# A change to a kernel

A Trainium2 kernel in raw Bass. Each change is traced through the code before it is run; then its result is given, and at the end why.

## The inputs

From the reference program:

~~~python
kernel_name = 'mk_adj_resnorm_d1_adj_128_269211'
_drawn_inputs = setup_inputs
def setup_inputs(seed: int = 0):
    np.random.seed(seed)
    _w = jnp.asarray
    def _rec_inputs():
        import jax
        import jax.numpy as jnp
        _gk = jax.random.key(seed)
        x = -9.806e-05 + 1 * jax.random.normal(jax.random.fold_in(_gk, 1), (8192, 128), jnp.float32)
        _a = jax.random.bernoulli(jax.random.fold_in(_gk, 2), 0.00390625, (8192, 8192))
        _a = jnp.logical_or(_a, jnp.eye(8192, dtype=bool))
        _af = _a.astype(jnp.float32)
        _af = _af * jax.random.uniform(jax.random.fold_in(_gk, 3), (8192, 8192), jnp.float32, 0.05, 1)
        adj = _af
        return x, adj
    x, adj = _rec_inputs()
    def _L0_gnn_setup():
        import jax, jax.numpy as jnp
        import numpy as np
        def _lap_mul(A, x):
            d = 1.0 / jnp.sqrt(jnp.sum(A, axis=-1))
            return d[:, None] * (A @ (d[:, None] * x))
        key = jax.random.key(seed)
        k1, k2, k3, k4, k5, k6 = jax.random.split(key, 6)
        N, D_IN, D_OUT = (4096, 128, 128)
        x = jax.random.normal(k1, (N, D_IN), dtype=jnp.float32)
        A = jax.random.uniform(k2, (N, N), dtype=jnp.float32)
        s1 = 1.0 / np.sqrt(D_IN)
        W1 = jax.random.uniform(k3, (D_IN, D_OUT), minval=-s1, maxval=s1, dtype=jnp.float32)
        b1 = jax.random.uniform(k4, (D_OUT,), minval=-s1, maxval=s1, dtype=jnp.float32)
        W2 = jax.random.uniform(k5, (D_IN, D_OUT), minval=-s1, maxval=s1, dtype=jnp.float32)
        b2 = jax.random.uniform(k6, (D_OUT,), minval=-s1, maxval=s1, dtype=jnp.float32)
        return {'x': x, 'A': A, 'W1': W1, 'b1': b1, 'W2': W2, 'b2': b2, 'sigma': 1, 'k': 4}
    _L0_gnn_all = _L0_gnn_setup()
    _L0_gnn_in = {k: v for k, v in _L0_gnn_all.items() if k in ('W1', 'b1', 'W2', 'b2', )}
    del _L0_gnn_all
    return {
        "x": x,
        "adj": adj,
        "L0_gnn_W1": _L0_gnn_in["W1"],
        "L0_gnn_b1": _L0_gnn_in["b1"],
        "L0_gnn_W2": _L0_gnn_in["W2"],
        "L0_gnn_b2": _L0_gnn_in["b2"],
    }
def setup_inputs(seed=0):
    import zlib
    import numpy as np
    out = dict(_drawn_inputs(seed))
    spreads = {}
    factors = {}
    for name, (base, spread) in spreads.items():
        noise = np.random.default_rng([zlib.crc32(name.encode()), seed]).standard_normal(out[name].shape)
        drawn = base * np.exp(spread * noise) if base else spread * noise
        out[name] = jnp.asarray(drawn.astype(out[name].dtype))
    for name, factor in factors.items():
        out[name] = (out[name] * factor).astype(out[name].dtype)
    return out
~~~

## The kernel

This version passes the check below. Parts that the changes do not touch are left out, as marked.

~~~python
import numpy as np
import concourse.bass as bass
from concourse import mybir
from contextlib import ExitStack
F32 = mybir.dt.float32
F32R = mybir.dt.float32r
U32 = mybir.dt.uint32
ALU = mybir.AluOpType
ACT = mybir.ActivationFunctionType
AX = mybir.AxisListType.X
N, D, P = 8192, 128, 128
T = N // P
BC = 512
B = N // BC
TB = BC // P
KNN, TOP = 4, 8
# ... lines 17 to 23 stand in the diff
SLOTS_A, SLOTS_B = 14, 4
SLOTS_2 = 6
# ... lines 26 to 31 stand in the diff
PIECES = GT // PT
RAW, SPLIT = 3, 2
LN_EPS, D2_EPS, SLOPE = 1e-5, 1e-10, 0.1
C_ID, C_WIN = 0, P
# ... lines 36 to 50 left out
def plan_ab():
# ... lines 52 to 62 left out
    for b in range(B):
        on_arrival = [q for q in loads[b] if q < b]
        ahead = sum(q < b - 1 for q in loads[b][:AHEAD + 1])
        late = [] if b == 0 else [(b - 1, b - 1)] + [(r, b - 1) for r in reversed(held(b - 1))]
        products.append([(b, q) for q in on_arrival[:ahead]] + late + [(b, q) for q in on_arrival[ahead:]])
# ... lines 68 to 77 stand in the diff
    closed = {b: max(prod_at[bq] for bq in flat if bq[0] == b) for b in range(B)}
    def left(n):
        b, q = one[n]
# ... lines 81 to 95 left out
    with ctx:
        top_of = {"next": -(-nc.sbuf_base // 64) * 64}
        def sb(name, shape, dt=F32, at=None):
            if at is None:
                at = top_of["next"]
                top_of["next"] += -(-int(np.prod(shape[1:])) * 4 // 64) * 64
            top_of[name] = at
            return nc.alloc_sbuf_tensor_at(name, shape, dt, offset=at)
        def sem(name):
            return ctx.enter_context(nc.semaphore(name))
        R1 = sb("R1", [P, 2 * N])
        R2 = sb("R2", [P, N])
        ring = sb("ring", [P, SLOTS_B, TB, BC])
        zh = sb("zh", [P, N], F32R)
        zl = sb("zl", [P, N], F32R)
        sqn = sb("sqn", [P, 2, BC], F32R)
        sel = sb("sel", [P, SQH, P], F32R)
        zst = sb("zst", [P, 2, 2, P], F32R)
        ident = sb("ident", [P, P])
        w1 = sb("w1", [P, D])
        w2 = sb("w2", [P, D])
        b1r = sb("b1r", [P, D])
        b2r = sb("b2r", [P, D])
# ... lines 119 to 123 left out
        d2s = sb("d2s", [P, T])
        sval_t = sb("sval_t", [P, T * KNN])
        tiny = sb("tiny", [P, 5, GT])
# ... lines 127 to 147 left out
        xgh = sb("xgh", [P, GT, D], F32R, at=over + 2 * SPLIT * PIECE * 4)
        acc = R2[:, 0:HB * BC]
# ... lines 150 to 153 left out
        xg = cut(GT * D).rearrange("p (j d) -> p j d", j=GT)
        flush = cut(BC)
        top = cut(GT * TOP).rearrange("p (j m) -> p j m", j=GT)
        place = cut(GT * TOP).bitcast(U32).rearrange("p (j m) -> p j m", j=GT)
        dist = cut(GT * KNN).rearrange("p (j m) -> p j m", j=GT)
        near = cut(GT * KNN).rearrange("p (j m) -> p j m", j=GT)
        sval = sval_t[:, :].rearrange("p (t m) -> p t m", t=T)
# ... lines 161 to 184 stand in the diff
        PS = ctx.enter_context(nc.psum_tensor("PS", [P, 8, BC], F32))
        gate = sem("gate")
        s_const = sem("s_const")
# ... lines 188 to 209 left out
        dve3 = sem("dve3")
        dve4 = sem("dve4")
        act1 = sem("act1")
        st_ok = sem("st_ok")
        gram = sem("gram")
        copied = sem("copied")
        placed = sem("placed")
        dist_ok = sem("dist_ok")
        near_ok = sem("near_ok")
        act3 = sem("act3")
        r2_ok = sem("r2_ok")
        root2_ok = sem("root2_ok")
# ... lines 222 to 254 stand in the diff
                self.eng, self.own, self.base, self.n = eng, own, base, 0
            def __call__(self, ins):
                self.n += 1
                ins.then_inc(self.own, 1)
                self.eng.wait_ge(self.own, self.base + self.n)
        def hold(eng):
            eng.sem_inc(gate, 1)
        def bcast(ap, n):
            return ap.unsqueeze(len(ap.shape)).to_broadcast(list(ap.shape) + [n])
        def newton(link, r, root, y0, a, y1):
            link(nc.vector.reciprocal(y0, root))
            link(nc.vector.tensor_tensor(a, y0, y0, ALU.mult))
            link(nc.vector.tensor_tensor(a, a, r, ALU.mult))
            link(nc.vector.tensor_scalar(a, a, -0.5, 1.5, ALU.mult, ALU.add))
            link(nc.vector.tensor_tensor(y1, y0, a, ALU.mult))
        blocks2 = list(reversed(range(B)))
        last_quad = {}
# ... lines 272 to 282 stand in the diff
        for k in range(late):
            at_k = (2 * k + 1) * NE // late
            turn[at_k // NE][at_k % NE].append((2, early + k))
        for k in range(early):
            at_k = 2 * NE + ((k + 1) * (GT - 2) * NE - 1) // early
            turn[at_k // NE][at_k % NE].append((1, k))
        @block.sync
        def _(sp):
            sp.dma_start(ident[:, :], consts[:, C_ID:C_ID + P]).then_inc(s_const, 16)
            sp.dma_start(e_raw, consts[:, C_E:C_E + SQH * P]).then_inc(s_const, 16)
            sp.dma_start(window, consts[:, C_WIN:C_WIN + WIN]).then_inc(s_const, 16)
            sp.dma_start(masks[:, :], consts[:, C_MASK:C_MASK + 2]).then_inc(s_const, 16)
            sp.dma_start(w1[:, :], W1).then_inc(s_const, 16)
            sp.dma_start(w2[:, :], W2).then_inc(s_const, 16)
            sp.dma_start(b1r[:, :], b1.partition_broadcast(P)).then_inc(s_const, 16)
            sp.dma_start(b2r[:, :], b2.partition_broadcast(P)).then_inc(s_const, 16)
            for n, (b, q) in enumerate(one + two):
                m = before_of[n]
                if m is not None and m >= n_one:
                    sp.wait_ge(prod2, m - n_one + 1)
                elif m is not None:
                    sp.wait_ge(rows_added, (B - 1) * (m // B) + max(m % B, 1))
                    if one[m] in prod_at:
                        sp.wait_ge(prod1, prod_at[one[m]])
                sp.dma_start(slots_a[slot_of[n]], at[b, q]).then_inc(ld_a[slot_of[n]], 16)
                if n == 1:
                    sp.dma_start(xs, x.rearrange("(t p) d -> p t d", p=P)).then_inc(s_x, 16)
            sp.wait_ge(prod2, len(two))
            sp.wait_ge(y_ok, B)
            sp.dma_start(xg, x[0:GT * P].rearrange("(t p) d -> p t d", p=P)).then_inc(s_xn, 16)
            def group_loads(g, first):
                for k in range(NP):
                    ib, p = k // PIECES, k % PIECES
                    if not first or k >= RAW:
                        sp.wait_ge(rest, g * NP + (k - RAW + 1))
                    half = p % (TB // PT) * PT
                    src = at[ib, bass.ds(g * (GT // TB) + p // (TB // PT), 1), :, half:half + PT, :]
                    sp.dma_start(raw[k % RAW], src.rearrange("o p k c -> p (o k) c")).then_inc(ld_b[k % RAW], 16)
                    if k == RAW - 1:
# ... lines 322 to 349 stand in the diff
            started = [0] * B
            def product(b, q):
                n = load_at[b, q]
                first = started[b] == 0
# ... lines 354 to 424 left out
            def scores(g, j, c, first):
# ... lines 426 to 430 left out
                for h in range(2):
                    cc = 2 * c + h
                    bank = PS[:, 2 * (c % 2) + h]
                    cols = slice(cc * BC, (cc + 1) * BC)
# ... lines 435 to 439 left out
            def piece(g, k):
                ib, p, s = k // PIECES, k % PIECES, k % SPLIT
                bank = PS[:, 4 + ib % 3]
                if p == 0:
                    if not (isinstance(g, int) and g == 0 and ib < 3):
                        pe.wait_ge(flushed, HB * g + ib - 2)
                    if ib == 0:
                        pe.wait_ge(xg_ok, g + 1)
                pe.wait_ge(rounded, NP * g + k + 1)
                for kk in range(PT):
                    t = p * PT + kk
                    pe.matmul(bank, xgh[:, t], ah[:, s, kk], start=p == 0 and kk == 0, stop=False)
                    pe.matmul(bank, xgl[:, t], ah[:, s, kk], start=False, stop=False)
                pe.wait_ge(rest, NP * g + k + 1)
                for kk in range(PT):
                    i = pe.matmul(bank, xgh[:, p * PT + kk], al[:, s, kk], start=False,
                                  stop=p == PIECES - 1 and kk == PT - 1)
                i.then_inc(prodb, 1)
            def group_pe(g):
                for j in range(GT):
                    for c in range(NE):
                        scores(g, j, c, isinstance(g, int) and g == 0)
                        for back, k in turn[j][c]:
                            if not isinstance(g, int) or g >= back:
                                piece(g - back, k)
            pe.wait_ge(sqn_ok, 1)
            for g in (0, 1, 2):
                group_pe(g)
            with pe.Fori(3, G) as g:
# ... lines 469 to 527 stand in the diff
            for b in range(B):
                act.wait_ge(sums_read, b + 1)
                act.activation(tiny[:, 0, 0:TB], rowsum[:, b * TB:(b + 1) * TB], ACT.Sqrt).then_inc(root_ok, 1)
# ... lines 531 to 555 left out
            def s_of_distances(g):
                act.wait_ge(dist_ok, g + 1)
                act.activation(dist, dist, ACT.Sqrt).then_inc(act3, 1)
                act.wait_ge(act3, g + 1)
                act.activation(near, dist, ACT.Exp, scale=-0.5).then_inc(near_ok, 1)
            def root_of_sums(g):
                act.wait_ge(r2_ok, g + 1)
                act.activation(tiny[:, 1], tiny[:, 0], ACT.Sqrt).then_inc(root2_ok, 1)
            def round_piece(g, k):
                turns = (NP // RAW) * g + k // RAW + 1
                n, k = NP * g + k, k % NP
                act.wait_ge(ld_b[k % RAW], 16 * turns)
                if not (isinstance(g, int) and n < SPLIT):
                    act.wait_ge(prodb, n - SPLIT + 1)
                act.activation(ah[:, k % SPLIT], raw[k % RAW], ACT.Copy).then_inc(rounded, 1)
            def flush_unit(g, ib):
                act.wait_ge(prodb, PIECES * (HB * g + ib + 1))
                if not (isinstance(g, int) and g == 0 and ib == 0):
                    act.wait_ge(added, HB * g + ib)
                act.activation(flush, PS[:, 4 + ib % 3], ACT.Copy).then_inc(flushed, 1)
            def group_act(g):
                first = isinstance(g, int) and g == 0
                for j in range(GT):
                    for c in range(NE):
# ... lines 580 to 584 left out
                        act.wait_ge(gram, NE * (GT * g + j) + c + 1)
                        act.activation(score[j % 2][:, c * EC:(c + 1) * EC],
                                       PS[:, 2 * (c % 2):2 * (c % 2) + 2].rearrange("p b c -> p (b c)"),
                                       ACT.Copy).then_inc(copied, 1)
# ... lines 589 to 598 left out
            round_piece(0, 0)
            for g in (1, 2):
                group_act(g)
# ... lines 602 to 642 stand in the diff
                if not (first and j < 2):
                    pool.wait_ge(gram, NE * (GT * g + j - 1))
                    hold(pool)
                t = (GT * g + j) * P
                pool.tensor_copy(zst[:, j % 2, 0], zh[:, bass.ds(t, P)]).then_inc(st_ok, 1)
                pool.tensor_copy(zst[:, j % 2, 1], zl[:, bass.ds(t, P)]).then_inc(st_ok, 1)
            def add_unit(g, ib):
                pool.wait_ge(flushed, HB * g + ib + 1)
                cols = acc[:, ib * BC:(ib + 1) * BC]
                pool.tensor_tensor(cols, cols, flush, ALU.add).then_inc(added, 1)
            def rest_of_piece(g, k):
                n, k = NP * g + k, k % NP
                pool.wait_ge(rounded, n + 1)
                pool.tensor_tensor(al[:, k % SPLIT], raw[k % RAW], ah[:, k % SPLIT].bitcast(F32), ALU.subtract)\
                    .then_inc(rest, 1)
            def group_pool(g):
                first = isinstance(g, int) and g == 0
# ... lines 660 to 675 left out
            rest_of_piece(0, 0)
            for g in (1, 2):
                group_pool(g)
            with pool.Fori(3, G - 1) as g:
# ... lines 680 to 714 stand in the diff
            v.memset(ones[:, :], 1.0).then_inc(dve, 1)
            link.n += 1
            v.wait_ge(s_const, 16 * 8)
            link(v.tensor_copy(sel[:, :, :].rearrange("p k m -> p (k m)"), e_raw))
            v.sem_inc(const_ok, 1)
# ... lines 720 to 730 left out
            def add_tiles(b):
                v.wait_ge(rows_added, (B - 1) * (b + 1))
                link(v.tensor_tensor(half, total[:, 0:2 * BC], total[:, 2 * BC:4 * BC], ALU.add))
                v.tensor_tensor(part, half[:, 0:BC], half[:, BC:2 * BC], ALU.add).then_inc(part_ok, 1)
# ... lines 735 to 737 left out
            def scale_xs(b):
                cols = slice(b * TB, (b + 1) * TB)
# ... lines 740 to 753 left out
            def make_y(pi):
# ... lines 755 to 758 left out
                cols = R2[:, b * BC:(b + 1) * BC]
# ... lines 760 to 776 left out
            def make_zl(pi):
                b = blocks2[pi]
                cols = slice(b * BC, (b + 1) * BC)
# ... lines 780 to 790 left out
            for h in range(2):
                hi = tmp[:, h * BC:(h + 1) * BC]
# ... lines 793 to 798 left out
            def base3(g):
                return K3 * g - (0 if is_first(g) else CHA + CHB)
            def find(g, j):
                before = 0 if is_first(g) else CHA if j == 0 else CHA + CHB
                v.wait_ge(copied, NE * (GT * g + j + 1))
                hold(v)
                v.max(top[:, j], score[j % 2]).then_inc(dve3, 1)
                v.wait_ge(dve3, base3(g) + before + j + 1)
                hold(v)
                v.max_index(place[:, j], top[:, j], score[j % 2]).then_inc(placed, 1)
            def chain_a(g):
                lk = Link(v, dve3, base3(g + 1))
                v.wait_ge(placed, GT * (g + 1))
# ... lines 812 to 814 left out
                v.tensor_scalar(dist, dist, 0.0, D2_EPS, ALU.max, ALU.add).then_inc(dist_ok, 1)
                hold(v)
                v.tensor_copy(sidx[:, bass.ds(g * GT, GT)], place[:, :, 0:KNN]).then_inc(idx_ok, 1)
                v.wait_ge(idx_ok, g + 1)
# ... lines 819 to 843 stand in the diff
                find(g, 0)
                if not is_first(g):
                    chain_b(g - 1, 1)
                for j in range(1, GT):
                    find(g, j)
# ... lines 849 to 931 stand in the diff
    adj = np.asarray(adj)
    at = np.ascontiguousarray(adj.reshape(B, BC, T // TB, TB, P).transpose(0, 2, 4, 3, 1))
    arrays = {
        "x": np.ascontiguousarray(x), "at": at,
        "W1": np.ascontiguousarray(L0_gnn_W1), "b1": np.ascontiguousarray(L0_gnn_b1),
        "W2": np.ascontiguousarray(L0_gnn_W2), "b2": np.ascontiguousarray(L0_gnn_b2),
        "consts": constants(),
    }
    nc = bacc.Bacc("TRN2", target_bir_lowering=False, num_devices=1)
# ... lines 941 to 946 stand in the diff
~~~

## The check

Each version is built for the chip and then run in the instruction-level simulator with its race detector on. The run must end, and the outputs must be finite and agree with the reference within bounds. A version can fail by a data race, a semaphore race, a deadlock, NaN or inf, wrong values, a read of memory that it has not written, or a refusal by the build. The simulator fills memory that was never written with NaN and refuses most reads of bytes that still belong to an earlier tile. The race detector takes semaphore waits and drains, with what follows from them, as order. Queue order serves between TensorE's matmuls and transposes, except in the row-tile case below; on another engine it does not order a compute instruction's write after an earlier compute instruction's read, whatever the distance. It also counts as data races, when nothing orders them, two engines on one PSUM bank and 32-partition quadrant, reads included; two matmuls from different row tiles of one tiling mode into one bank and quadrant; and two Pool instructions in which different Q7 cores both read or both write the same 16 partitions, the cores being counted from each operand's start partition. A wait on an engine's compute instruction covers its earlier compute instructions. Most reads of SBUF or PSUM bytes last written under another tensor's name are refused, padding included.

## Change 1, to the kernel above

~~~diff
--- before.py
+++ after.py
@@ -17,7 +17,6 @@
 GT = 8
 G = T // GT
 HB = 9
-HEAVY, LIGHT = 0, 1
 EC = 2 * BC
 NE = N // EC
 SQH = B // 2
@@ -26,6 +25,12 @@
 YB = 7
 DEFER = (0, 1, 2, 2, 3, 3, 3, 2, 2, 1, 0, 0, 0, 0, 0, 0)
 AHEAD = 3
+RAW_T = 4
+BY_POOL = 2
+LIGHTS, HEAVIES = range(HB), range(HB, B)
+LAST = (G - 1) * GT // TB
+FIN = (0, 1, 2, 3, 9, 4, 5, 10, 6, 7, 11, 8, 12, 13, 14, 15)
+FIN_AT = (27, 33, 39, 46, 52, 58, 65, 71, 77, 84, 90, 96, 103, 109, 116, 129)
 SLOT = TB * BC
 PT = 2
 PIECE = PT * BC
@@ -68,10 +73,17 @@
     products.append([(B - 1, B - 1)] + [(r, B - 1) for r in held(B - 1)])
     two = [(b, q) for b in reversed(range(B)) for q in range(b + 1, B) if b not in held(q)]
     return loads, products, two
-def build(nc, x, at, W1, b1, W2, b2, consts, out, xs_dram):
+def plan_tail():
+    quads = [(HB, h) for h in range(LAST)]
+    quads += [(b, h) for b in LIGHTS for h in range(LAST, B)]
+    quads += [(HB, h) for h in range(LAST, B)]
+    quads += [(b, h) for b in HEAVIES[1:] for h in range(B)]
+    return quads
+def build(nc, x, at, W1, b1, W2, b2, consts, out, xs_dram, xh_dram, xl_dram):
     loads, products, two = plan_ab()
     one = [(b, q) for b in range(B) for q in loads[b]]
     n_one = len(one)
+    tail = plan_tail()
     load_at = {bq: n for n, bq in enumerate(one)}
     flat = [bq for part_ in products for bq in part_]
     prod_at = {bq: n + 1 for n, bq in enumerate(flat)}
@@ -161,24 +173,27 @@
         sidx = cut(T * KNN).bitcast(U32).rearrange("p (t m) -> p t m", t=T)
         assert at_[0] + GT * D <= N
         xgl = sb("xgl", [P, GT, D], F32R, at=top_of["R2"] + 4 * at_[0])
-        xsc = R1[:, 0:N].rearrange("p (t d) -> p t d", d=D)
+        xsh = sb("xsh", [P, T, D], F32R, at=top_of["zh"])
+        xsl = sb("xsl", [P, T, D], F32R, at=top_of["zl"])
+        raw_t = [R1[:, k * SLOT:(k + 1) * SLOT].rearrange("p (k c) -> p k c", c=BC) for k in range(RAW_T - 1)]
+        raw_t.append(sb("raw_last", [P, TB, BC], at=top_of["sqn"])[:, :, :])
+        ah_t = [sb(f"ah_t{k}", [P, TB, BC], F32R, at=top_of["ring"] + k * SLOT * 4) for k in range(2)]
+        al_t = [sb("al_t0", [P, TB, BC], F32R, at=top_of["ring"] + 2 * SLOT * 4),
+                sb("al_t1", [P, TB, BC], F32R, at=top_of["R1"] + (RAW_T - 1) * SLOT * 4)]
         bt = [N]
         def cut1(n):
             bt[0] += n
             return R1[:, bt[0] - n:bt[0]]
-        gx = [cut1(TB * KNN * D).rearrange("p (j m d) -> p (j m) d", j=TB, m=KNN) for _ in range(2)]
+        gx = [cut1(TB * KNN * D).rearrange("p (j m d) -> p j m d", j=TB, m=KNN) for _ in range(2)]
         gs = [cut1(BC).rearrange("p (j d) -> p j d", j=TB) for _ in range(2)]
         yf = [cut1(BC) for _ in range(2)]
         xb = [cut1(BC).rearrange("p (j d) -> p j d", j=TB) for _ in range(2)]
         res = [cut1(BC).rearrange("p (j d) -> p j d", j=TB) for _ in range(2)]
-        small = sb("small", [P, 2 * TB * (2 * KNN + 1 + 6 + 2 + 1)])
+        small = sb("small", [P, 2 * TB * (6 + 2 + 1)])
         ct = [0]
         def cut2(n):
             ct[0] += n
             return small[:, ct[0] - n:ct[0]]
-        gidx = [cut2(TB * KNN).bitcast(U32) for _ in range(2)]
-        gval = [cut2(TB * KNN) for _ in range(2)]
-        gd2 = [cut2(TB) for _ in range(2)]
         stats = [cut2(TB * 6).rearrange("p (j s) -> p j s", j=TB) for _ in range(2)]
         mv = [cut2(TB * 2).rearrange("p (j s) -> p j s", j=TB) for _ in range(2)]
         rstd = [cut2(TB) for _ in range(2)]
@@ -222,33 +237,36 @@
         s_xn = sem("s_xn")
         xg_ok = sem("xg_ok")
         s_xg = sem("s_xg")
+        s_xg_last = sem("s_xg_last")
         acc0 = sem("acc0")
         ld_b = [sem(f"ld_b{s}") for s in range(RAW)]
         prodb = sem("prodb")
         flushed = sem("flushed")
         added = sem("added")
-        s_xsc = sem("s_xsc")
-        ld_c = [sem(f"ld_c{s}") for s in range(SLOTS_B)]
-        prod4 = sem("prod4")
+        s_split = sem("s_split")
+        s_xs = [sem(f"s_xs{k}") for k in range(3)]
+        ld_t = [sem(f"ld_t{k}") for k in range(RAW_T)]
         rounded = sem("rounded")
         rest = sem("rest")
         idx_ok = sem("idx_ok")
         xgh_ok = sem("xgh_ok")
-        def pair(name):
-            return [sem(f"{name}_{k}") for k in ("heavy", "light")]
-        dve4, fin = pair("dve4"), pair("fin")
-        gi_ok = pair("gi_ok")
-        s_gx = pair("s_gx")
-        wt_ok = pair("wt_ok")
-        gs_ok = pair("gs_ok")
-        u_ok = pair("u_ok")
-        yf_ok = pair("yf_ok")
-        v_ok = pair("v_ok")
-        s_xb = pair("s_xb")
-        var_ok = pair("var_ok")
-        std_ok = pair("std_ok")
-        out_ok = pair("out_ok")
-        s_out = pair("s_out")
+        rnd_t = sem("rnd_t")
+        al_pool = sem("al_pool")
+        al_dve = sem("al_dve")
+        prod_t = sem("prod_t")
+        light_ok = sem("light_ok")
+        s_gx = [sem(f"s_gx{k}") for k in range(2)]
+        wt_ok = sem("wt_ok")
+        gs_ok = sem("gs_ok")
+        u_ok = sem("u_ok")
+        yf_light = sem("yf_light")
+        yf_heavy = sem("yf_heavy")
+        v_ok = sem("v_ok")
+        s_xb = [sem(f"s_xb{k}") for k in range(2)]
+        var_ok = sem("var_ok")
+        std_ok = sem("std_ok")
+        out_ok = sem("out_ok")
+        s_out = [sem(f"s_out{k}") for k in range(2)]
         block = ctx.enter_context(nc.Block())
         class Link:
             def __init__(self, eng, own, base):
@@ -272,11 +290,20 @@
         for n, (b, q) in enumerate(two):
             last_quad[b] = n + 1
         CHA, CHB = 2, 9
-        TWO = HB - (B - HB)
         def is_first(n):
             return isinstance(n, int) and n == 0
-        def lights(s):
-            return [2 * s, 2 * s + 1] if isinstance(s, int) and s < TWO else [s + TWO]
+        n_light = [sum(b in LIGHTS for b in FIN[:f + 1]) for f in range(B)]
+        n_heavy = [f + 1 - n_light[f] for f in range(B)]
+        def wait_rest(eng, u):
+            if u < BY_POOL:
+                eng.wait_ge(al_pool, u + 1)
+            else:
+                eng.wait_ge(al_dve, u - BY_POOL + 1)
+        def wait_yf(eng, f):
+            if FIN[f] in LIGHTS:
+                eng.wait_ge(yf_light, n_light[f])
+            else:
+                eng.wait_ge(yf_heavy, n_heavy[f])
         LATE, NP = 2, HB * PIECES
         early, late = (HB - LATE) * PIECES, LATE * PIECES
         turn = [[[] for _ in range(NE)] for _ in range(GT)]
@@ -322,28 +349,38 @@
                         sp.wait_ge(xg_ok, g + 1)
                         dst = xs_dram[bass.ds(g * GT * P, GT * P)]
                         sp.dma_start(dst.rearrange("(t p) d -> p t d", p=P), xg).then_inc(s_xg, 16)
-                        if not (isinstance(g, int) and g == G - 1):
-                            sp.wait_ge(s_xg, 16 * (g + 1))
-                            src = x[bass.ds((g + 1) * GT * P, GT * P)]
-                            sp.dma_start(xg, src.rearrange("(t p) d -> p t d", p=P)).then_inc(s_xn, 16)
+                        dst = xh_dram[bass.ds(g, 1)].rearrange("o p t d -> p (o t) d")
+                        sp.dma_start(dst, xgh[:, :, :].bitcast(F32)).then_inc(s_split, 16)
+                        dst = xl_dram[bass.ds(g, 1)].rearrange("o p t d -> p (o t) d")
+                        sp.dma_start(dst, xgl[:, :, :].bitcast(F32)).then_inc(s_split, 16)
+                        sp.wait_ge(s_xg, 16 * (g + 1))
+                        src = x[bass.ds((g + 1) * GT * P, GT * P)]
+                        sp.dma_start(xg, src.rearrange("(t p) d -> p t d", p=P)).then_inc(s_xn, 16)
             group_loads(0, True)
             with sp.Fori(1, G - 1) as g:
                 group_loads(g, False)
-            group_loads(G - 1, False)
-            sp.wait_ge(s_xg, 16 * G)
-            sp.wait_ge(placed, T)
-            sp.dma_start(xsc, xs_dram.rearrange("(t p) d -> p t d", p=P)).then_inc(s_xsc, 16)
-            sp.wait_ge(prodb, G * NP)
-            def step_loads(s, first):
-                for h in range(B):
-                    slot = h % SLOTS_B
-                    if not first or h >= SLOTS_B:
-                        sp.wait_ge(prod4, s * B + (h - SLOTS_B + 1))
-                    src = at[bass.ds(HB + s, 1), h]
-                    sp.dma_start(ring[:, slot], src.rearrange("o p k c -> p (o k) c")).then_inc(ld_c[slot], 16)
-            step_loads(0, True)
-            with sp.Fori(1, B - HB) as s:
-                step_loads(s, False)
+            def load_t(u):
+                b, h = tail[u]
+                if u >= RAW_T:
+                    wait_rest(sp, u - RAW_T)
+                sp.dma_start(raw_t[u % RAW_T], at[b, h]).then_inc(ld_t[u % RAW_T], 16)
+            def load_xs(g):
+                dst = xsh[:, g * GT:(g + 1) * GT].bitcast(F32)
+                sp.dma_start(dst, xh_dram[g]).then_inc(s_xs[g >= 2], 16)
+                dst = xsl[:, g * GT:(g + 1) * GT].bitcast(F32)
+                sp.dma_start(dst, xl_dram[g]).then_inc(s_xs[g >= 2], 16)
+            sp.wait_ge(s_split, 32 * (G - 1))
+            sp.wait_ge(gram, NE * T)
+            sp.wait_ge(placed, T - 1)
+            load_xs(0)
+            load_t(0)
+            load_xs(1)
+            for u in range(1, RAW_T):
+                load_t(u)
+            for g in range(2, G - 1):
+                load_xs(g)
+            for u in range(RAW_T, len(tail)):
+                load_t(u)
         @block.tensor
         def _(pe):
             pe.wait_ge(const_ok, 1)
@@ -469,59 +506,64 @@
                 group_pe(g)
             for k in range(early, NP):
                 piece(G - 2, k)
-            for k in range(NP):
-                piece(G - 1, k)
-            pe.wait_ge(s_xsc, 16)
-            pe.wait_ge(flushed, HB * G)
-            def quads(s, hs):
-                for h in hs:
-                    slot = h % SLOTS_B
-                    pe.wait_ge(ld_c[slot], 16 * ((B // SLOTS_B) * s + h // SLOTS_B + 1))
-                    if h == 0 and not is_first(s):
-                        pe.wait_ge(yf_ok[HEAVY], s)
-                    for kk in range(TB):
-                        i = pe.matmul(PS[:, HEAVY], xsc[:, h * TB + kk], ring[:, slot, kk],
-                                      start=h == 0 and kk == 0, stop=h == B - 1 and kk == TB - 1)
-                    i.then_inc(prod4, 1)
-            def gathered(k, n):
-                if k == LIGHT and not is_first(n):
-                    pe.wait_ge(yf_ok[k], n)
-                pe.wait_ge(gs_ok[k], n + 1)
-                for j in range(TB):
-                    i = pe.matmul(PS[:, k, j * P:(j + 1) * P], gs[k][:, j], ident[:, :],
-                                  start=k == LIGHT, stop=True, skip_group_check=True)
-                i.then_inc(u_ok[k], 1)
-            def times_w2(k, n):
-                pe.wait_ge(yf_ok[k], n + 1)
-                if not is_first(n):
-                    pe.wait_ge(var_ok[k], n)
-                for j in range(TB):
-                    i = pe.matmul(PS[:, 2 + k, j * P:(j + 1) * P], yf[k][:, j * P:(j + 1) * P], w2[:, :],
+            pe.wait_ge(copied, NE * T)
+            pe.wait_ge(flushed, HB * (G - 1))
+            def quad(u):
+                b, h = tail[u]
+                light, s = b in LIGHTS, u % 2
+                bank = PS[:, 2 + b % 2] if light else PS[:, (b - HB) % 2]
+                first, last = h == (LAST if light else 0), light and h == B - 1
+                if first and light and b >= 2:
+                    pe.wait_ge(light_ok, b - 1)
+                if first and not light and b >= HB + 2:
+                    pe.wait_ge(yf_heavy, b - HB - 1)
+                if light:
+                    pe.wait_ge(xg_ok, G)
+                elif h < 4:
+                    pe.wait_ge(s_xs[0], 64)
+                elif h < LAST:
+                    pe.wait_ge(s_xs[1], 32 * (G - 3))
+                else:
+                    pe.wait_ge(s_xs[2], 32)
+                pe.wait_ge(rnd_t, u + 1)
+                for k in range(TB):
+                    t = h * TB + k
+                    hi = xgh[:, t % GT] if light else xsh[:, t]
+                    lo = xgl[:, t % GT] if light else xsl[:, t]
+                    pe.matmul(bank, hi, ah_t[s][:, k], start=first and k == 0, stop=False)
+                    pe.matmul(bank, lo, ah_t[s][:, k], start=False, stop=False)
+                wait_rest(pe, u)
+                for k in range(TB):
+                    t = h * TB + k
+                    hi = xgh[:, t % GT] if light else xsh[:, t]
+                    i = pe.matmul(bank, hi, al_t[s][:, k], start=False, stop=last and k == TB - 1)
+                i.then_inc(prod_t, 1)
+            def gathered(f):
+                light = FIN[f] in LIGHTS
+                bank = PS[:, 4 + f % 2] if light else PS[:, (FIN[f] - HB) % 2]
+                if f >= 2:
+                    wait_yf(pe, f - 2)
+                pe.wait_ge(gs_ok, f + 1)
+                for j in range(TB):
+                    i = pe.matmul(bank[:, j * P:(j + 1) * P], gs[f % 2][:, j], ident[:, :],
+                                  start=light, stop=True, skip_group_check=True)
+                i.then_inc(u_ok, 1)
+            def times_w2(f):
+                wait_yf(pe, f)
+                if f >= 2:
+                    pe.wait_ge(var_ok, f - 1)
+                for j in range(TB):
+                    i = pe.matmul(PS[:, 6 + f % 2, j * P:(j + 1) * P], yf[f % 2][:, j * P:(j + 1) * P], w2[:, :],
                                   start=True, stop=True)
-                i.then_inc(v_ok[k], 1)
-            def step_pe(s):
-                ls = lights(s)
-                quads(s, [0, 1])
-                if not is_first(s):
-                    times_w2(HEAVY, s - 1)
-                quads(s, [2, 3, 4])
-                gathered(LIGHT, ls[0])
-                quads(s, [5, 6])
-                times_w2(LIGHT, ls[0])
-                quads(s, [7, 8, 9, 10, 11])
-                if len(ls) > 1:
-                    gathered(LIGHT, ls[1])
-                    quads(s, [12, 13])
-                    times_w2(LIGHT, ls[1])
-                    quads(s, [14, 15])
-                else:
-                    quads(s, [12, 13, 14, 15])
-                gathered(HEAVY, s)
-            for s in range(TWO):
-                step_pe(s)
-            with pe.Fori(TWO, B - HB) as s:
-                step_pe(s)
-            times_w2(HEAVY, B - HB - 1)
+                i.then_inc(v_ok, 1)
+            for u in range(len(tail)):
+                quad(u)
+                for f in range(B):
+                    if u == FIN_AT[f]:
+                        gathered(f)
+                    if u == FIN_AT[f] + 2:
+                        times_w2(f)
+            times_w2(B - 1)
         @block.scalar
         def _(act):
             saved = 0
@@ -602,41 +644,63 @@
             with act.Fori(3, G) as g:
                 group_act(g)
             for k in range(early, NP):
-                round_piece(G - 2, k + 1)
+                if k + 1 < NP:
+                    round_piece(G - 2, k + 1)
                 if k % PIECES == 0:
                     flush_unit(G - 2, k // PIECES - 1)
-            s_of_distances(G - 1)
-            root_of_sums(G - 1)
-            for k in range(NP):
-                if k + 1 < NP:
-                    round_piece(G - 1, k + 1)
-                if k % PIECES == 0:
-                    flush_unit(*((G - 1, k // PIECES - 1) if k else (G - 2, HB - 1)))
-            flush_unit(G - 1, HB - 1)
-            def block_io(k, n, row):
-                if not is_first(n):
-                    act.wait_ge(out_ok[k], n)
-                act.dma_start(xb[k], x[bass.ds(row, BC)].rearrange("(t p) d -> p t d", p=P)).then_inc(s_xb[k], 16)
-                if k == HEAVY:
-                    act.wait_ge(u_ok[k], n + 1)
-                    if not is_first(n):
-                        act.wait_ge(v_ok[k], n)
-                    act.activation(yf[k], PS[:, k], ACT.Copy).then_inc(yf_ok[k], 1)
-                act.wait_ge(var_ok[k], n + 1)
-                act.activation(rstd[k], mv[k][:, :, 1], ACT.Sqrt).then_inc(std_ok[k], 1)
-                act.wait_ge(out_ok[k], n + 1)
-                act.dma_start(out[bass.ds(row, BC)].rearrange("(t p) d -> p t d", p=P), res[k])\
-                   .then_inc(s_out[k], 16)
-            def step_act(s):
-                for l in lights(s):
-                    block_io(LIGHT, l, l * BC)
-                block_io(HEAVY, s, (HB + s) * BC)
-            for s in range(TWO):
-                step_act(s)
-            with act.Fori(TWO, B - HB) as s:
-                step_act(s)
-            act.wait_ge(s_out[HEAVY], 16 * (B - HB))
-            act.wait_ge(s_out[LIGHT], 16 * HB)
+            flush_unit(G - 2, HB - 1)
+            act.wait_ge(prodb, NP * (G - 1))
+            def round_t(u):
+                act.wait_ge(ld_t[u % RAW_T], 16 * (u // RAW_T + 1))
+                if u >= 2:
+                    act.wait_ge(prod_t, u - 1)
+                act.activation(ah_t[u % 2][:, :, :], raw_t[u % RAW_T], ACT.Copy).then_inc(rnd_t, 1)
+            def load_xb(f):
+                if f >= 2:
+                    act.wait_ge(out_ok, f - 1)
+                src = x[FIN[f] * BC:(FIN[f] + 1) * BC]
+                act.dma_start(xb[f % 2], src.rearrange("(t p) d -> p t d", p=P)).then_inc(s_xb[f % 2], 16)
+            def weigh(f, j):
+                act.wait_ge(s_gx[f % 2], 16 * TB * KNN * (f // 2 + 1))
+                t = FIN[f] * TB + j
+                for m in range(KNN):
+                    i = act.activation(gx[f % 2][:, j, m], gx[f % 2][:, j, m], ACT.Copy, scale=sval[:, t, m:m + 1])
+                i.then_inc(wt_ok, 1)
+            def heavy_y(f):
+                act.wait_ge(u_ok, f + 1)
+                if f >= 2:
+                    act.wait_ge(v_ok, f - 1)
+                act.activation(yf[f % 2], PS[:, (FIN[f] - HB) % 2], ACT.Copy).then_inc(yf_heavy, 1)
+            def root_var(f):
+                act.wait_ge(var_ok, f + 1)
+                act.activation(rstd[f % 2], mv[f % 2][:, :, 1], ACT.Sqrt).then_inc(std_ok, 1)
+            def store(f):
+                act.wait_ge(out_ok, f + 1)
+                dst = out[FIN[f] * BC:(FIN[f] + 1) * BC]
+                act.dma_start(dst.rearrange("(t p) d -> p t d", p=P), res[f % 2]).then_inc(s_out[f % 2], 16)
+            for u in range(len(tail)):
+                round_t(u)
+                if u == 1:
+                    s_of_distances(G - 1)
+                if u == 2:
+                    root_of_sums(G - 1)
+                    act.wait_ge(placed, T)
+                for f in range(B):
+                    if u == FIN_AT[f] - 8:
+                        load_xb(f)
+                    if 0 <= u - FIN_AT[f] + 7 < TB:
+                        weigh(f, u - FIN_AT[f] + 7)
+                    if u == FIN_AT[f] + 1 and FIN[f] in HEAVIES:
+                        heavy_y(f)
+                    if u == FIN_AT[f] + 6:
+                        root_var(f)
+                    if u == FIN_AT[f] + 8:
+                        store(f)
+            heavy_y(B - 1)
+            root_var(B - 1)
+            store(B - 1)
+            for k in range(2):
+                act.wait_ge(s_out[k], 16 * B // 2)
         @block.gpsimd
         def _(pool):
             def stationary(g, j, first):
@@ -680,35 +744,33 @@
                 group_pool(g)
             group_pool(G - 1)
             for k in range(early, NP):
-                rest_of_piece(G - 2, k + 1)
+                if k + 1 < NP:
+                    rest_of_piece(G - 2, k + 1)
                 if k % PIECES == 0:
                     add_unit(G - 2, k // PIECES - 1)
-            for k in range(NP):
-                if k + 1 < NP:
-                    rest_of_piece(G - 1, k + 1)
-                if k % PIECES == 0:
-                    add_unit(*((G - 1, k // PIECES - 1) if k else (G - 2, HB - 1)))
-            add_unit(G - 1, HB - 1)
-            pool.wait_ge(s_xg, 16 * G)
-            def gather(k, n):
-                pool.wait_ge(gi_ok[k], n + 1)
-                hold(pool)
-                for i in range(TB * KNN):
-                    pool.indirect_dma_start(
-                        gx[k][:, i], None, xs_dram,
-                        bass.IndirectOffsetOnAxis(ap=gidx[k][:, i:i + 1], axis=0)).then_inc(s_gx[k], 16)
-            gather(LIGHT, 0)
-            gather(HEAVY, 0)
-            def step_gathers(s):
-                for l in lights(s):
-                    if not (isinstance(l, int) and l == HB - 1):
-                        gather(LIGHT, l + 1)
-                if not (isinstance(s, int) and s == B - HB - 1):
-                    gather(HEAVY, s + 1)
-            for s in range(TWO):
-                step_gathers(s)
-            with pool.Fori(TWO, B - HB - 1) as s:
-                step_gathers(s)
+            add_unit(G - 2, HB - 1)
+            for u in range(BY_POOL):
+                pool.wait_ge(rnd_t, u + 1)
+                pool.tensor_tensor(al_t[u % 2][:, :, :], raw_t[u % RAW_T], ah_t[u % 2][:, :, :].bitcast(F32),
+                                   ALU.subtract).then_inc(al_pool, 1)
+            pool.wait_ge(xg_ok, G)
+            dst = xs_dram[(G - 1) * GT * P:G * GT * P]
+            pool.dma_start(dst.rearrange("(t p) d -> p t d", p=P), xg).then_inc(s_xg_last, 16)
+            pool.wait_ge(gram, NE * T)
+            pool.dma_start(xsh[:, (G - 1) * GT:].bitcast(F32), xgh[:, :, :].bitcast(F32)).then_inc(s_xs[2], 16)
+            pool.dma_start(xsl[:, (G - 1) * GT:].bitcast(F32), xgl[:, :, :].bitcast(F32)).then_inc(s_xs[2], 16)
+            pool.wait_ge(idx_ok, G)
+            pool.wait_ge(s_xg, 16 * (G - 1))
+            pool.wait_ge(s_xg_last, 16)
+            for f in range(B):
+                if f >= 2:
+                    pool.wait_ge(gs_ok, f - 1)
+                for j in range(TB):
+                    for m in range(KNN):
+                        pool.indirect_dma_start(
+                            gx[f % 2][:, j, m], None, xs_dram,
+                            bass.IndirectOffsetOnAxis(ap=sidx[:, FIN[f] * TB + j, m:m + 1], axis=0))\
+                            .then_inc(s_gx[f % 2], 16)
         @block.vector
         def _(v):
             link = Link(v, dve, 0)
@@ -819,25 +881,35 @@
                 hold(v)
             def chain_b(g, behind):
                 lk = Link(v, dve3, base3(g + 1) + CHA + behind)
-                tiles, d2g = bass.ds(g * GT, GT), tiny[:, 4]
+                near_sums(g, lk)
+                scale_of_rows(g, lk)
+                scale_xg(g, lk)
+                assert lk.n == CHB
+            def near_sums(g, lk):
+                tiles = bass.ds(g * GT, GT)
                 v.wait_ge(near_ok, g + 1)
                 lk(v.tensor_reduce(tiny[:, 2], near, AX, ALU.add))
                 v.tensor_tensor(tiny[:, 0], tiny[:, 2], rowsum[:, tiles], ALU.add).then_inc(r2_ok, 1)
                 v.wait_ge(r2_ok, g + 1)
                 hold(v)
                 lk(v.tensor_copy(sval[:, tiles], near))
+            def scale_of_rows(g, lk):
+                tiles, d2g = bass.ds(g * GT, GT), tiny[:, 4]
                 v.wait_ge(root2_ok, g + 1)
                 newton(lk, tiny[:, 0], tiny[:, 1], tiny[:, 3], tiny[:, 2], d2g)
                 hold(v)
                 lk(v.tensor_copy(d2s[:, tiles], d2g))
+            def scale_xg(g, lk):
+                d2g = tiny[:, 4]
                 v.wait_ge(s_xn, 16 * (g + 1))
                 lk(v.tensor_tensor(xg, xg, bcast(d2g, D), ALU.mult))
                 if not is_first(g):
                     v.wait_ge(prodb, NP * g)
+                    hold(v)
+                    v.wait_ge(s_split, 32 * g)
                 v.tensor_copy(xgh[:, :, :], xg).then_inc(xgh_ok, 1)
                 v.wait_ge(xgh_ok, g + 1)
                 v.tensor_tensor(xgl[:, :, :], xg, xgh[:, :, :].bitcast(F32), ALU.subtract).then_inc(xg_ok, 1)
-                assert lk.n == CHB
             def group_dve(g):
                 if not is_first(g):
                     chain_a(g - 1)
@@ -849,83 +921,87 @@
             group_dve(0)
             with v.Fori(1, G) as g:
                 group_dve(g)
+            lt = Link(v, dve4, 0)
+            def rest_t(u):
+                v.wait_ge(rnd_t, u + 1)
+                if u >= 2:
+                    v.wait_ge(prod_t, u - 1)
+                v.tensor_tensor(al_t[u % 2][:, :, :], raw_t[u % RAW_T], ah_t[u % 2][:, :, :].bitcast(F32),
+                                ALU.subtract).then_inc(al_dve, 1)
+            def light_sum(b):
+                v.wait_ge(prod_t, tail.index((b, B - 1)) + 1)
+                cols = acc[:, b * BC:(b + 1) * BC]
+                v.tensor_tensor(cols, cols, PS[:, 2 + b % 2], ALU.add).then_inc(light_ok, 1)
+            def neighbours(f):
+                v.wait_ge(wt_ok, TB * (f + 1))
+                lt(v.tensor_tensor(gx[f % 2][:, :, 0:2], gx[f % 2][:, :, 0:2], gx[f % 2][:, :, 2:4], ALU.add))
+                if f >= 2:
+                    v.wait_ge(u_ok, f - 1)
+                v.tensor_tensor(gs[f % 2], gx[f % 2][:, :, 0], gx[f % 2][:, :, 1], ALU.add).then_inc(gs_ok, 1)
+            def light_y(f):
+                v.wait_ge(u_ok, f + 1)
+                v.wait_ge(light_ok, FIN[f] + 1)
+                if f >= 2:
+                    v.wait_ge(v_ok, f - 1)
+                v.tensor_tensor(yf[f % 2], PS[:, 4 + f % 2], acc[:, FIN[f] * BC:(FIN[f] + 1) * BC], ALU.add)\
+                 .then_inc(yf_light, 1)
+            def add_bias(f):
+                v.wait_ge(s_xb[f % 2], 16 * (f // 2 + 1))
+                lt(v.tensor_tensor(xb[f % 2], xb[f % 2], b2r[:, :].unsqueeze(1).to_broadcast([P, TB, D]), ALU.add))
+            def residual(f):
+                v.wait_ge(v_ok, f + 1)
+                for j in range(TB):
+                    t = FIN[f] * TB + j
+                    i = v.scalar_tensor_tensor(xb[f % 2][:, j], PS[:, 6 + f % 2, j * P:(j + 1) * P], d2s[:, t:t + 1],
+                                               xb[f % 2][:, j], ALU.mult, ALU.add)
+                lt(i)
+            def moments(f):
+                for j in range(TB):
+                    i = v.bn_stats(stats[f % 2][:, j], xb[f % 2][:, j])
+                lt(i)
+                for j in range(TB):
+                    i = v.bn_aggr(mv[f % 2][:, j], stats[f % 2][:, j])
+                lt(i)
+                v.tensor_scalar(mv[f % 2][:, :, 1], mv[f % 2][:, :, 1], LN_EPS, None, ALU.add).then_inc(var_ok, 1)
+            def normalize(f):
+                v.wait_ge(std_ok, f + 1)
+                lt(v.reciprocal(rstd[f % 2], rstd[f % 2]))
+                if f >= 2:
+                    v.wait_ge(s_out[f % 2], 16 * (f // 2))
+                for j in range(TB):
+                    i = v.tensor_scalar(res[f % 2][:, j], xb[f % 2][:, j], mv[f % 2][:, j, 0:1],
+                                        rstd[f % 2][:, j:j + 1], ALU.subtract, ALU.mult)
+                i.then_inc(out_ok, 1)
             chain_a(G - 1)
-            chain_b(G - 1, 0)
-            LKF, LKD = 2, 7
-            v.wait_ge(added, HB * G)
-            def fetch(k, n):
-                lk = Link(v, dve4[k], LKF * n)
-                tiles = bass.ds(((HB + n) if k == HEAVY else n) * TB, TB)
-                if not is_first(n):
-                    v.wait_ge(gs_ok[k], n)
-                hold(v)
-                lk(v.tensor_copy(gidx[k], sidx[:, tiles].rearrange("p t m -> p (t m)")))
-                hold(v)
-                lk(v.tensor_copy(gval[k], sval[:, tiles].rearrange("p t m -> p (t m)")))
-                assert lk.n == LKF
-                v.sem_inc(gi_ok[k], 1)
-            def weigh(k, n):
-                v.wait_ge(s_gx[k], 16 * TB * KNN * (n + 1))
-                i = v.tensor_tensor(gx[k], gx[k], bcast(gval[k], D), ALU.mult)
-                i.then_inc(wt_ok[k], 1)
-                v.wait_ge(wt_ok[k], n + 1)
-                if not is_first(n):
-                    v.wait_ge(u_ok[k], n)
-                v.tensor_reduce(gs[k], gx[k].rearrange("p (j m) d -> p j d m", m=KNN), AX, ALU.add)\
-                 .then_inc(gs_ok[k], 1)
-            def finish(k, n):
-                lk = Link(v, fin[k], LKD * n)
-                ib = (HB + n) if k == HEAVY else n
-                if k == LIGHT:
-                    v.wait_ge(u_ok[k], n + 1)
-                    if not is_first(n):
-                        v.wait_ge(v_ok[k], n)
-                    v.tensor_tensor(yf[k], PS[:, k], acc[:, bass.ds(n * BC, BC)], ALU.add).then_inc(yf_ok[k], 1)
-                hold(v)
-                lk(v.tensor_copy(gd2[k], d2s[:, bass.ds(ib * TB, TB)]))
-                v.wait_ge(s_xb[k], 16 * (n + 1))
-                lk(v.tensor_tensor(xb[k], xb[k], b2r[:, :].unsqueeze(1).to_broadcast([P, TB, D]), ALU.add))
-                v.wait_ge(v_ok[k], n + 1)
-                for j in range(TB):
-                    i = v.scalar_tensor_tensor(xb[k][:, j], PS[:, 2 + k, j * P:(j + 1) * P], gd2[k][:, j:j + 1],
-                                               xb[k][:, j], ALU.mult, ALU.add)
-                lk(i)
-                hold(v)
-                for j in range(TB):
-                    i = v.bn_stats(stats[k][:, j], xb[k][:, j])
-                lk(i)
-                hold(v)
-                for j in range(TB):
-                    i = v.bn_aggr(mv[k][:, j], stats[k][:, j])
-                lk(i)
-                v.tensor_scalar(mv[k][:, :, 1], mv[k][:, :, 1], LN_EPS, None, ALU.add).then_inc(var_ok[k], 1)
-                v.wait_ge(std_ok[k], n + 1)
-                lk(v.reciprocal(rstd[k], rstd[k]))
-                if not is_first(n):
-                    v.wait_ge(s_out[k], 16 * n)
-                for j in range(TB):
-                    i = v.tensor_scalar(res[k][:, j], xb[k][:, j], mv[k][:, j, 0:1], rstd[k][:, j:j + 1],
-                                        ALU.subtract, ALU.mult)
-                lk(i)
-                assert lk.n == LKD
-                v.sem_inc(out_ok[k], 1)
-            fetch(LIGHT, 0)
-            fetch(HEAVY, 0)
-            def step_dve(s):
-                for l in lights(s):
-                    weigh(LIGHT, l)
-                    if not (isinstance(l, int) and l == HB - 1):
-                        fetch(LIGHT, l + 1)
-                    finish(LIGHT, l)
-                weigh(HEAVY, s)
-                if not (isinstance(s, int) and s == B - HB - 1):
-                    fetch(HEAVY, s + 1)
-                finish(HEAVY, s)
-            for s in range(TWO):
-                step_dve(s)
-            with v.Fori(TWO, B - HB - 1) as s:
-                step_dve(s)
-            step_dve(B - HB - 1)
+            lk = Link(v, dve3, base3(G) + CHA)
+            for u in range(BY_POOL, len(tail)):
+                if u == 3:
+                    near_sums(G - 1, lk)
+                if u == 4:
+                    scale_of_rows(G - 1, lk)
+                    scale_xg(G - 1, lk)
+                    v.wait_ge(added, HB * (G - 1))
+                rest_t(u)
+                for b in LIGHTS:
+                    if u == tail.index((b, B - 1)) + 2:
+                        light_sum(b)
+                for f in range(B):
+                    if u == FIN_AT[f] - 3:
+                        neighbours(f)
+                    if u == FIN_AT[f] + 1 and FIN[f] in LIGHTS:
+                        light_y(f)
+                    if u == FIN_AT[f] + 2:
+                        add_bias(f)
+                    if u == FIN_AT[f] + 4:
+                        residual(f)
+                    if u == FIN_AT[f] + 5:
+                        moments(f)
+                    if u == FIN_AT[f] + 6:
+                        normalize(f)
+            add_bias(B - 1)
+            residual(B - 1)
+            moments(B - 1)
+            normalize(B - 1)
 def kernel(x, adj, L0_gnn_W1, L0_gnn_b1, L0_gnn_W2, L0_gnn_b2):
     import concourse.bacc as bacc
     from concourse.bass_utils import run_bass_kernel_spmd
@@ -941,6 +1017,7 @@
     ins = {k: nc.dram_tensor(k, a.shape, F32, kind="ExternalInput").ap() for k, a in arrays.items()}
     out = nc.dram_tensor("out", (N, D), F32, kind="ExternalOutput").ap()
     xs_dram = nc.dram_tensor("xs_dram", (N, D), F32, kind="Internal").ap()
-    build(nc, **ins, out=out, xs_dram=xs_dram)
+    xh_dram, xl_dram = (nc.dram_tensor(n, (G, P, GT, D), F32, kind="Internal").ap() for n in ("xh_dram", "xl_dram"))
+    build(nc, **ins, out=out, xs_dram=xs_dram, xh_dram=xh_dram, xl_dram=xl_dram)
     r = run_bass_kernel_spmd(nc, [arrays], core_ids=[0])
     return r.results[0]["out"]
~~~

### Trace

1. Hunks in diff order.
   - Constants: `HEAVY, LIGHT` go; `RAW_T`, `BY_POOL`, `LIGHTS`, `HEAVIES`, `LAST`, `FIN`, `FIN_AT` come.
   - `plan_tail` builds the list of tail quads; `build` takes `xh_dram`, `xl_dram`.
   - SBUF: `xsh`/`xsl` alias `zh`/`zl`; `raw_t` lies in R1 and over `sqn`; `ah_t` and `al_t0` lie in `ring`; `al_t1` lies in R1; `small` shrinks.
   - Semaphores: most of the heavy/light pairs become single ones (`s_gx`, `s_xb` and `s_out` stay lists of two, `fin` and `gi_ok` go), plus `s_xg_last`, `rnd_t`, `al_pool`, `al_dve`, `prod_t`, `light_ok`, `yf_light`, `yf_heavy`, `s_split`, `s_xs`, `ld_t`.
   - Helpers: `n_light`, `n_heavy`, `wait_rest`, `wait_yf`.
   - Sync: stores of `xgh`/`xgl` to DRAM, then tail loads.
   - Tensor: unrolled `quad`, `gathered`, `times_w2` over banks 0-7.
   - Scalar: `round_t`, `weigh`, `heavy_y`, stores.
   - Pool: two remainders, `xsh` tail copies, gathers.
   - Vector: `chain_b` split in three; tail schedule.
   - Host: two more DRAM tensors.

2. Sizes. T = 64, GT = 8, G = 8, TB = 4, B = 16, HB = 9, so `LAST` = 7*8//4 = 14. `tail` holds (9, 0..13) at u = 0..13, lights 0..8 with h = 14, 15 at u = 14..31, (9, 14) and (9, 15) at u = 32, 33, then blocks 10..15 with 16 quads each. Block 10 is u = 34..49, 11 is 50..65, 12 is 66..81, 13 is 82..97, 14 is 98..113, 15 is 114..129. The total is 130, which agrees with the last `FIN_AT` of 129.

3. SBUF aliases. `raw_last` needs 4*512*4 = 8192 bytes; `sqn` (4096) and the following `sel` (8*128*4 = 4096) give exactly that. Its load comes after `sp.wait_ge(gram, NE * T)`, when the scores are over. `raw_t` 0..2 take R1 elements 0..6143 and `al_t1` takes 6144..8191. The `cut1` pieces take 4096 + 4*1024 = 8192 elements from N upwards. The score half below N is free once `placed` reaches 63, which sync awaits. The definitions of `over` and `raw` are left out, so their overlap with `al_t0` cannot be read off the page and is not guessed at.

4. Does anything overwrite `xgh` while its store reads it? `scale_xg` has `v.wait_ge(s_split, 32 * g)`; both DMAs of groups 0..g-1 sum to exactly 32*g, and group g's stores come only after `xg_ok` g+1. For g = 7 the wait is 224, which is all of them. That closes it. `s_xs[0]` totals 64, `s_xs[1]` 5*32 = 160 = 32*(G-3), and `s_xs[2]` 32; every wait is on a full total.

5. `chain_b` count: `near_sums` 2 links, `newton` 5, `d2s` 1, `xg` 1, so 9 = `CHB`. The tail's Link starts at `base3(G) + CHA`, where the removed call `chain_b(G - 1, 0)` also started. The counts agree.

6. Start of the tail. quad(0) needs `s_xs[0]` 64, `rnd_t` 1 and `al_pool` 1; Scalar's round_t(0) needs only `ld_t[0]` 16 and `prodb` 252, all produced. round_t(2) needs `prod_t` 1, from quad(0). Vector's rest_t(2) needs `rnd_t` 3, then near_sums needs `near_ok` 8, given at Scalar's u = 1. root_of_sums after round_t(2) needs `r2_ok` 8, given before rest_t(3). scale_xg runs at u = 4, well before quad(14) asks for `xg_ok` 8. No cycle up to here.

7. Light banks, 2 + b%2. Light b's last quad is u = 15 + 2b and `light_sum(b)` runs at u = 17 + 2b on Vector. Light b+2 first appears at u = 18 + 2b and waits `light_ok` b+1. Vector at 17 + 2b needs `rnd_t` 18 + 2b, which needs `prod_t` 16 + 2b, already given by quad 15 + 2b. These move forward.

8. Heavy banks, (b - HB) % 2: block 9 in bank 0, 10 in bank 1, 11 in bank 0. The reuse guard is `if first and not light and b >= HB + 2: pe.wait_ge(yf_heavy, b - HB - 1)`. For block 11 at u = 50, h = 0, `first` is true, so PE waits `yf_heavy` >= 1 before that quad's matmuls.

9. Who raises `yf_heavy` to 1? Only `heavy_y(f)` does, and its first call is for the first heavy entry of `FIN`. `FIN` = (0, 1, 2, 3, 9, ...), so that is f = 4. It begins with `act.wait_ge(u_ok, f + 1)`, here 5. `u_ok` is incremented only by `gathered(f)` on the tensor queue, one per call, so 5 needs gathered(4).

10. When is gathered(4) issued? The PE loop is `quad(u)` and then `if u == FIN_AT[f]: gathered(f)`. `FIN_AT` = (27, 33, 39, 46, 52, ...), so gathered(4) stands after quad(52). Its PE stream position is thus behind quad(50), whose semaphore wait blocks it. The other four gathered calls, at 27, 33, 39 and 46, bring `u_ok` to 4 only.

11. Might another increment break this? `yf_heavy` appears in `heavy_y` and in waits, nowhere else; light blocks raise `yf_light`. Instructions after the wait on the same PE stream cannot be reached, as each engine has its own program counter, which the Trainium skill's architecture overview states. The cycle is quad(50) → `yf_heavy` 1 → heavy_y(4) → `u_ok` 5 → gathered(4), after quad(52). Scalar stalls too: round_t(52) needs `prod_t` 51.

12. Is the guard misread through an index? With b = 11, b - HB - 1 = 1 and `HEAVIES[1:]` begins at 10, so block 11 does start at 34 + 16 = 50. The same pattern recurs later: block 12 starts at 66 and needs block 10's y, gathered at 71; block 13 starts at 82 and needs 11's, gathered at 90. So it is not an off-by-one in one entry.

13. Remaining places, briefly. Gathers wait `idx_ok` 8, `s_xg` 112 and `s_xg_last`, so `xs_dram` is complete. `gx` reuse waits `gs_ok` f-1. `res` reuse waits `s_out`. The DMA into `xsh` goes through F32 views on both sides, so there is no cast on sync's queue. The Trainium skill does not say whether the builder minds a float32r matmul operand filled that way.

14. Weighing. No earlier race or unwritten read is established by the printed lines. The wait at quad(50) can never be met on any schedule, since its only increment depends on an instruction later in the same stream. Forecast: the kernel stops on a deadlock in the tail.

Verdict before the run: it deadlocks (chance of passing: 3 in 100).

### Result

The version deadlocked.

~~~text
DeadlockException: Deadlock detected!
simulate(): machine quiescent with 29 timeline(s) still parked — deadlock:
  core 0 I-10822: parked on SemWait { wait: SyncWait { sync_type: semaphore, id: 189, ant_name: Some("out_ok"), wait_mode: sem_ge_imm, wait_value: Some(1), wait_reg: None }, receive_overhead_ns: 4 }
  core 0 I-12450: parked on SemWait { wait: SyncWait { sync_type: semaphore, id: 180, ant_name: Some("gs_ok"), wait_mode: sem_ge_imm, wait_value: Some(3), wait_reg: None }, receive_overhead_ns: 8 }
  core 0 I-1435: parked on SemWait { wait: SyncWait { sync_type: semaphore, id: 174, ant_name: Some("al_dve"), wait_mode: sem_ge_imm, wait_value: Some(31), wait_reg: None }, receive_overhead_ns: 0 }
  core 0 I-14737: parked on SemWait { wait: SyncWait { sync_type: semaphore, id: 172, ant_name: Some("rnd_t"), wait_mode: sem_ge_imm, wait_value: Some(33), wait_reg: None }, receive_overhead_ns: 11 }
  core 0 I-7426: parked on SemWait { wait: SyncWait { sync_type: semaphore, id: 172, ant_name: Some("rnd_t"), wait_mode: sem_ge_imm, wait_value: Some(33), wait_reg: None }, receive_overhead_ns: 29 }
[cut]
~~~

## Why change 1 failed

Another version passed the same check. Against the failing version:

~~~diff
--- before.py
+++ after.py
@@ -29,7 +29,7 @@
 BY_POOL = 2
 LIGHTS, HEAVIES = range(HB), range(HB, B)
 LAST = (G - 1) * GT // TB
-FIN = (0, 1, 2, 3, 9, 4, 5, 10, 6, 7, 11, 8, 12, 13, 14, 15)
+FIN = (0, 1, 2, 9, 3, 10, 4, 11, 5, 12, 6, 7, 13, 8, 14, 15)
 FIN_AT = (27, 33, 39, 46, 52, 58, 65, 71, 77, 84, 90, 96, 103, 109, 116, 129)
 SLOT = TB * BC
 PT = 2
@@ -512,7 +512,7 @@
                 b, h = tail[u]
                 light, s = b in LIGHTS, u % 2
                 bank = PS[:, 2 + b % 2] if light else PS[:, (b - HB) % 2]
-                first, last = h == (LAST if light else 0), light and h == B - 1
+                first, last = h == (LAST if light else 0), h == B - 1
                 if first and light and b >= 2:
                     pe.wait_ge(light_ok, b - 1)
                 if first and not light and b >= HB + 2:
@@ -686,7 +686,7 @@
                     root_of_sums(G - 1)
                     act.wait_ge(placed, T)
                 for f in range(B):
-                    if u == FIN_AT[f] - 8:
+                    if u == FIN_AT[f] - 3:
                         load_xb(f)
                     if 0 <= u - FIN_AT[f] + 7 < TB:
                         weigh(f, u - FIN_AT[f] + 7)
~~~

`load_xb(f)` holds `act.wait_ge(out_ok, f - 1)` and is called at `if u == FIN_AT[f] - 8:`. For f = 2 that is u = 39 - 8 = 31, so after `round_t(31)` the Scalar stream waits for `out_ok` 1. Only `normalize(0)` raises it, on Vector at u = 27 + 6 = 33, behind `rest_t(32)` and `rest_t(33)`, and after `v.wait_ge(std_ok, f + 1)`. The awaited `rnd_t` 33 and `std_ok` 1 come from `round_t(32)` and `root_var(0)` (u = 33), both later in the blocked Scalar stream.

The message matches: `out_ok` 1; two waits on `rnd_t` 33, by value `quad(32)` and `rest_t(32)`; `al_dve` 31, sync's `load_t(36)`; `gs_ok` 3, Pool's f = 4.

The deciding rule comes from the code: one engine's stream cannot pass a wait met only by its own later instruction. Changing -8 to -3 puts the call at u = 36, past 33, and cures it. The new `FIN` cures a further deadlock that this run never reached. The second hunk, `last`, changes only the `stop` flag of a heavy block's last matmul and touches no wait. A chip would hang as well: the skill's hang page names unsatisfiable semaphore waits as a cause.

The trace in hindsight. The outcome was reached by a wrong cause. Steps 8 to 11 decided it with a cycle at `quad(50)`. By the code that cycle is real, though not run: the tensor engine stopped at `quad(32)`. The new `FIN` puts block 9 at f = 3, gathered at 46, before 50, so the passing version lacks it.

Step 7 is false for light 8: "These move forward". Its `light_sum` stands at u = 33 and needs `rnd_t` 34; Scalar stopped at 32.

Step 13 checked `gx` and `res` reuse but left out `xb`, whose `out_ok` wait is the fault. Step 3 left the overlap of `raw` and `al_t0` to unprinted lines. The message shows that the program was built, which settles step 13's float32r doubt for the builder.

To carry over. When buffer-reuse waits are placed at offsets in an unrolled schedule, compare each wait's slot with the slot of its producer and of everything that producer needs from the waiting engine: here `FIN_AT[f] - 8` against `FIN_AT[f - 2] + 6`, for every such wait and not only the first cycle found.
